# A change to a kernel

A Trainium2 kernel in Tile. Each change is traced through the code before it is run; then its result is given, and at the end why.

## The inputs

From the reference program:

~~~python
kernel_name = 'mk_decoder_postln_d1_seqx_r2_1d0daa'
~~~

The reference program's inputs, by name, type and shape:

~~~text
x: float32 [8, 224, 512]
ctx_768: float32 [8, 750, 384]
L0_attn_norm_w: float32 [512]
L0_attn_Wq: float32 [512, 1024]
L0_attn_Wkv: float32 [512, 2048]
L0_attn_Wo: float32 [1024, 512]
L0_attn_q_gamma: float32 [16, 64]
L0_attn_k_gamma: float32 [16, 64]
L0_xattn_Wq: float32 [512, 1024]
L0_xattn_Wk: float32 [384, 1024]
L0_xattn_Wv: float32 [384, 1024]
L0_xattn_Wo: float32 [1024, 512]
L0_xattn_bo: float32 [512]
L0_ffn_w_gate: float32 [2048, 512]
L0_ffn_w_up: float32 [2048, 512]
L0_ffn_w_down: float32 [512, 2048]
~~~

## The kernel

This version passes the check below. Parts that the changes do not touch are left out, as marked.

~~~python
from contextlib import ExitStack
import concourse.bass as bass
import concourse.tile as tile
from concourse import mybir
from concourse._compat import with_exitstack
from concourse.masks import make_identity
F32 = mybir.dt.float32
BF16 = mybir.dt.bfloat16
AF = mybir.ActivationFunctionType
ALU = mybir.AluOpType
AX = mybir.AxisListType
PSUM = bass.MemoryType.PSUM
ENGINES = {
    mybir.EngineType.PE,
    mybir.EngineType.DVE,
    mybir.EngineType.Activation,
    mybir.EngineType.Pool,
}
B, S, DIM = 8, 224, 512
SC, CD = 750, 384
HEADS, DH = 16, 64
INNER = HEADS * DH
HID = 2048
P = 128
Q32 = 32
KEYS = ((0, P), (P, S - P))
NT = len(KEYS)
NX = B * S // P
KD = DIM // P
KC = CD // P
NPAIR = HEADS // 2
CT = 125
NCT = SC // CT
HALF = SC // 2
QH = 4
NCHUNK = 4
CHUNK = DIM * HID // P // NCHUNK
PIECE = 1024
SOFTCLAMP = 50.0
SCALE = DH**-0.5
RMS_EPS = 1.1920928955078125e-07
LN_EPS = 1e-5
CLIP = 1e-5
ROUND = 12582912.0
@with_exitstack
def decoder_block(ctx: ExitStack, tc: tile.TileContext, a: dict, out: bass.AP):
    nc = tc.nc
    const = ctx.enter_context(tc.tile_pool(name="const", bufs=1))
    resid = ctx.enter_context(tc.tile_pool(name="resid", bufs=1))
    wpool = ctx.enter_context(tc.tile_pool(name="weights", bufs=4))
    stat = ctx.enter_context(tc.tile_pool(name="stat", bufs=4))
    x = [resid.tile([P, DIM], F32, name=f"x{i}") for i in range(NX)]
    x_in = a["x"].rearrange("b s d -> (b s) d")
    x_out = out.rearrange("b s d -> (b s) d")
    def load_x(i):
        nc.sync.dma_start(out=x[i], in_=x_in[i * P : (i + 1) * P, :])
    def load_w(name, k, n, part=0):
        w = wpool.tile([P, k, n], F32, tag="w", name=name)
        src = a[name][:, part * n : (part + 1) * n].rearrange("(k p) n -> p k n", p=P)
        for c in range(0, n, 512):
            nc.sync.dma_start(out=w[:, :, c : c + 512], in_=src[:, :, c : c + 512])
        return w
    ws = [wpool.tile([P, KD, INNER], F32, tag="w", name=n) for n in ("wq", "wk", "wv")]
    def load_cols(j, c0, c1):
        name, at = (("attn_Wq", 0), ("attn_Wkv", 0), ("attn_Wkv", INNER))[j]
        src = a[name].rearrange("(k p) n -> p k n", p=P)
        nc.sync.dma_start(out=ws[j][:, :, c0:c1], in_=src[:, :, at + c0 : at + c1])
    norm_w = const.tile([P, KD, 1], F32, name="norm_w")
    nc.sync.dma_start(out=norm_w[:, :, 0], in_=a["norm_w"])
    load_x(0)
    load_cols(0, 0, P)
# ... lines 72 to 74 left out
    gam = const.tile([P, 2, NPAIR, 1], F32, name="gam")
    nc.sync.dma_start(out=gam[:, 0, :, 0], in_=a["q_gamma"])
    nc.sync.dma_start(out=gam[:, 1, :, 0], in_=a["k_gamma"])
    load_cols(2, 0, 512)
    for cols in ((P, 2 * P), (2 * P, INNER)):
        for j in range(2):
            load_cols(j, *cols)
    for i in range(4, NX // 2):
        load_x(i)
    load_cols(2, 512, INNER)
    wq, wk, wv = ws
    for i in range(NX // 2, NX):
        load_x(i)
    wo = load_w("attn_Wo", INNER // P, DIM)
    ident = const.tile([P, P], F32, name="ident")
    make_identity(nc, ident)
    ident16 = const.tile([P, P], BF16, name="ident16")
    nc.vector.tensor_copy(ident16, ident)
    mhalf = const.tile([P, 1], F32, name="mhalf")
    nc.gpsimd.memset(mhalf, -0.5)
    ones = const.tile([P, P], F32, name="ones")
    nc.gpsimd.memset(ones, 1.0)
    gscale = const.tile([P, 2, NPAIR, 1], F32, name="gscale")
    def rsqrt(y, v):
        nc.gpsimd.tensor_tensor(
            y, v, mhalf.to_broadcast([P, v.shape[-1]]), ALU.pow
        )
    def statistics(y, mv, ve):
        st = stat.tile([P, 6], F32, name="ln_st")
        nc.vector.bn_stats(st, y)
        nc.vector.bn_aggr(mv, st)
        nc.vector.tensor_scalar(ve, mv[:, 1:2], LN_EPS, None, ALU.add)
    def layernorm(tiles):
        n = len(tiles)
        mv = stat.tile([P, n, 2], F32, tag=f"ln_mv{n}", name="ln_mv")
        ve = stat.tile([P, n, 1], F32, tag=f"ln_ve{n}", name="ln_ve")
        rs = stat.tile([P, n, 1], F32, tag=f"ln_rs{n}", name="ln_rs")
        for j, i in enumerate(tiles):
            statistics(x[i], mv[:, j, :], ve[:, j, :])
        rsqrt(rs[:, :, 0], ve[:, :, 0])
        def scale():
            for j, i in enumerate(tiles):
                nc.vector.tensor_scalar(
                    x[i], x[i], mv[:, j, 0:1], rs[:, j, :], ALU.subtract, ALU.mult
                )
        return scale
    def pieces(i):
        at = i * P
        while at < (i + 1) * P:
            b = at // S
            n = min((i + 1) * P, (b + 1) * S) - at
            yield b, at - b * S, at - i * P, n
            at += n
# ... lines 128 to 130 left out
    completes = [range(S * b // P, S * (b + 1) // P) for b in range(B)]
    def key_pieces(i):
        for b, c, at, n in pieces(i):
            while n:
                kt = c // P
                row = c % P
                m = min([n, P - row] + [64 if s == 64 else 32 for s in (row, at) if s])
                yield b, kt, row, at, m
                c, at, n = c + m, at + m, n - m
    def project_out(ps, oT, w, i, name, pairs=(0, NPAIR), mm=None):
        if pairs[0] == 0:
            mm = ps.tile([P, DIM], F32, tag="mm", name=name)
# ... lines 143 to 155 left out
    G = 2 * S
    NG = B // 2
    NS = NG * NPAIR
    NB = S // Q32
    TAIL = G % P
# ... lines 161 to 163 left out
    with tc.tile_pool(name="a_sb", bufs=2) as sb, tc.tile_pool(
        name="a_mm", bufs=3, space=PSUM
    ) as ps_mm, tc.tile_pool(name="a_sc", bufs=2, space=PSUM) as ps_sc, tc.tile_pool(
        name="a_ov", bufs=1, space=PSUM
    ) as ps_ov, tc.manual_schedule(engines=ENGINES):
        xnT = sb.tile([P, KD, 2 * G], F32, name="xnT", bufs=1)
        rms = stat.tile([P, NX], F32, name="rms", bufs=1)
        rms_rs = stat.tile([P, NX], F32, name="rms_rs", bufs=1)
        trs, mms = {}, {}
        xn, qk, sq_qk, inv, v, oT, rcs = {}, {}, {}, {}, {}, {}, {}
        prs = [sb.tile([P, 2, NT, S], F32, name=f"pr{i}", bufs=1) for i in range(2)]
        for pr in prs:
            nc.gpsimd.memset(pr[KEYS[1][1] :, :, 1], 0.0)
        def square(i):
            sq = sb.tile([P, DIM], F32, name="sq_x", bufs=1)
            nc.scalar.activation(sq, x[i], AF.Square, accum_out=rms[:, i : i + 1])
        def rms_norms(i0, i1):
            r = rms[:, i0:i1]
            nc.vector.tensor_scalar(r, r, 1.0 / DIM, RMS_EPS, ALU.mult, ALU.add)
            rsqrt(rms_rs[:, i0:i1], r)
        def scale_x(i, eng=None):
            xn[i] = sb.tile([P, DIM], F32, name="xn")
            rs = rms_rs[:, i : i + 1]
            if eng is None:
                nc.scalar.activation(xn[i], x[i], AF.Identity, scale=rs)
            else:
                eng.tensor_scalar(xn[i], x[i], rs, None, ALU.mult)
        def transpose_xn(i):
            y = xn.pop(i)
            trs[i] = tr = ps_mm.tile([P, KD, P], F32, tag="mm", name="tr_x")
            for k in range(KD):
                nc.tensor.transpose(tr[:, k, :], y[:, k * P : (k + 1) * P], ident)
        def copy_xn(i):
            c = i * P % (2 * G)
            nc.vector.tensor_tensor(
                xnT[:, :, c : c + P], trs.pop(i), norm_w.to_broadcast([P, KD, P]),
                ALU.mult,
            )
        def project_qk(m):
            for w in range(2):
                block_qk(m, w, (0, G))
        def block_qk(m, w, cols):
            g, hp = divmod(m, NPAIR)
            c0, c1 = cols
            if (w, c0) == (0, 0):
                qk[m] = sb.tile([P, 2, G], F32, name="qk", bufs=3)
                sq_qk[m] = sb.tile([P, 2, G], F32, name="sq_qk")
            if c0 == 0:
                mms[w] = ps_mm.tile([P, G], F32, tag="mm", name="mm_qk")
# ... lines 213 to 224 left out
        def head_norms(m):
            quarter = sb.tile([P, 4 * NB], F32, name="nm_q", bufs=1)
# ... lines 227 to 230 left out
            other = sb.tile([P, 4 * NB], F32, name="nm_o", bufs=1)
# ... lines 232 to 238 left out
            inv[m] = sb.tile([P, 2, 2 * NB, 1], F32, name="nm_i")
            rsqrt(inv[m].rearrange("p w b o -> p (w b o)"), quarter)
        def scale_qk(m):
            rb, r = sq_qk.pop(m), inv.pop(m)
            for w in range(2):
                nc.vector.transpose(rb[:, w], r[:, w].to_broadcast([P, 2 * NB, Q32]))
            for w in range(2):
                nc.vector.scalar_tensor_tensor(
                    qk[m][:, w], qk[m][:, w], gscale[:, w, m % NPAIR, :], rb[:, w],
                    ALU.mult, ALU.mult,
                )
        def project_v(i, c):
            mm = ps_mm.tile([P, 512], F32, tag="mm", name="mm_v")
# ... lines 252 to 260 left out
            for b, kt, row, at, n in key_pieces(i):
                if (b, c) not in v:
                    v[b, c] = sb.tile([P, NT, 512], F32, name="v", bufs=6)
                nc.scalar.copy(v[b, c][row : row + n, kt, :], mm[at : at + n, :])
        def self_scores(m):
            qT, kT = qk[m][:, 0], qk[m][:, 1]
            scs = []
            for u in range(2):
                sc = ps_sc.tile([P, 2, 512], F32, name="sc_a")
# ... lines 270 to 291 left out
        def inverse_sums(m):
            quarter = sb.tile([P, 2, 2, NB, NT, P // Q32], F32, name="sm_q", bufs=1)
# ... lines 294 to 305 left out
            tot = sb.tile([Q32, 2, 2, NB], F32, name="sm_t", bufs=1)
# ... lines 307 to 310 left out
            isum = sb.tile([P, 2, 2 * NB, 1], F32, name="sm_i", bufs=1)
# ... lines 312 to 320 left out
            rcs[m] = sb.tile([P, 2, S], F32, name="rc_a", bufs=1)
# ... lines 322 to 328 left out
        def self_values(m):
            g, hp = divmod(m, NPAIR)
            ov = ps_ov.tile([P, 2, 256], F32, name="ov_a")
            for u in range(2):
                vt, pr = v[2 * g + u, hp // 4], prs[u]
                for kt, (_, n) in enumerate(KEYS):
                    for j in range(2):
                        h0, c = j * DH, (2 * hp + j) % 8 * DH
                        nc.tensor.matmul(
                            ov[h0 : h0 + DH, u, :S],
                            lhsT=vt[:n, kt, c : c + DH],
                            rhs=pr[:n, j, kt, :],
                            start=(kt == 0),
                            stop=(kt == NT - 1),
                        )
            oT[m] = sb.tile([P, 2, S], F32, name="oT", bufs=14)
            nc.vector.tensor_tensor(oT[m], ov[:, :, :S], rcs.pop(m), ALU.mult)
            if g % 2 == 0:
                if hp == 0:
                    tails[g] = sb.tile([P, NPAIR, TAIL], F32, name="oT_tail", bufs=1)
                nc.gpsimd.tensor_copy(tails[g][:, hp, :], oT[m][:, 1, S - TAIL :])
        def self_output(g, i, hp0=0, hp1=NPAIR):
            if hp0 == 0:
                outs[i] = ps_mm.tile([P, DIM], F32, tag="mm", name="mm_o")
            mm = outs[i]
            at = i * P - g * G
            for hp in range(hp0, hp1):
                o = oT[g * NPAIR + hp].rearrange("p u q -> p (u q)")
                if at < 0:
                    parts = ((0, tails[g - 1][:, hp, :]), (TAIL, o[:, : P - TAIL]))
                else:
                    parts = ((0, o[:, at : at + P]),)
                for row, lhsT in parts:
                    nc.tensor.matmul(
                        mm[row : row + lhsT.shape[-1], :],
                        lhsT=lhsT,
                        rhs=wo[:, hp, :],
                        start=(hp == 0),
                        stop=(hp == NPAIR - 1),
                    )
            if hp1 < NPAIR:
                return
            nc.vector.tensor_tensor(x[i], mm, x[i], ALU.add)
            due.append(i)
        tails, outs, due, scales = {}, {}, [], []
        for i in range(4):
            square(i)
        rms_norms(0, 1)
# ... lines 377 to 392 left out
        block_qk(0, 1, (0, G))
        nc.vector.tensor_scalar(gscale, gam, 1.0, DH**0.5, ALU.add, ALU.mult)
        head_norms(0)
        project_v(0, 0)
# ... lines 397 to 403 left out
        for m in range(NS):
            g, hp = divmod(m, NPAIR)
            if m > 0:
                self_values(m - 1)
            self_scores(m)
            for i in due:
                scales.append(layernorm([i]))
            due.clear()
            if m + 1 < NS:
                scale_qk(m + 1)
            if m + 2 < NS:
                project_qk(m + 2)
            sums = inverse_sums(m)
            next(sums)
            if m + 2 < NS:
                head_norms(m + 2)
            c = 1 - hp // 4
            tiles = opened[g + hp // 4] if g + hp // 4 < NG else ()
            if hp % 4 < len(tiles):
                project_v(tiles[hp % 4], c)
            for _ in sums:
                pass
            for f in scales:
                f()
            scales.clear()
            ahead = opened[g + 1] if g + 1 < NG else ()
            if 2 <= hp < 2 + len(ahead):
                transpose_xn(ahead[hp - 2])
                copy_xn(ahead[hp - 2])
            if hp in out_at[g]:
                self_output(g - 1, closed[g - 1][out_at[g].index(hp)])
            if hp == 0:
                for i in ahead:
                    square(i)
                if ahead:
                    rms_norms(ahead[0], ahead[-1] + 1)
            if 1 <= hp < 1 + len(ahead):
                scale_x(ahead[hp - 1])
            if m == NS - 3:
                xwk = load_w("xattn_Wk", KC, INNER)
                xwq = load_w("xattn_Wq", KD, INNER)
                xwv = load_w("xattn_Wv", KC, INNER)
        last = closed[NG - 1]
        for i in last[:2]:
            self_output(NG - 1, i, 0, NPAIR - 1)
        self_values(NS - 1)
        for i in last[:2]:
            self_output(NG - 1, i, NPAIR - 1)
        for i in last[2:]:
            self_output(NG - 1, i)
        for i in due:
            layernorm([i])()
    wmean = const.tile([P, 3], F32, name="wmean")
    wscale = const.tile([P, 3], F32, name="wscale")
    parts = const.tile([P, 3, NCHUNK], F32, name="w_parts")
    dram = ctx.enter_context(tc.tile_pool(name="dram", bufs=1, space=bass.MemoryType.DRAM))
    ternary = [dram.tile([P, NCHUNK, CHUNK], BF16, name=f"tern{i}") for i in range(3)]
    wdeq = const.tile([P, 3], F32, name="wdeq")
    rounder = const.tile([P, 1], F32, name="rounder")
    nc.vector.memset(rounder, ROUND)
    unrounder = const.tile([P, 1], F32, name="unrounder")
    nc.vector.memset(unrounder, -ROUND)
    ln_mv = const.tile([P, NX, 2], F32, name="ln_mvs")
    ln_ve = const.tile([P, NX, 1], F32, name="ln_ves")
    ln_rs = const.tile([P, NX, 1], F32, name="ln_rss")
    x_mx = const.tile([P, NX, 1], F32, name="x_mx")
    x_qs = const.tile([P, NX, 1], F32, name="x_qs")
    x_deq = const.tile([P, NX, 2], F32, name="x_deq")
    quant = ctx.enter_context(tc.tile_pool(name="quant", bufs=1, reuse_waits="tile"))
    xqTs = {}
    def roots(i0, i1):
        rsqrt(ln_rs[:, i0:i1, 0], ln_ve[:, i0:i1, 0])
    def normalise_x(i):
        nc.vector.tensor_scalar(
            x[i], x[i], ln_mv[:, i, 0:1], ln_rs[:, i, :], ALU.subtract, ALU.mult
        )
        nc.vector.tensor_reduce(
            x_mx[:, i, :], x[i], AX.X, ALU.max, apply_absolute_value=True
        )
    def row_scale(qs, mx):
        nc.vector.tensor_scalar(mx, mx, CLIP, None, ALU.max)
        nc.vector.reciprocal(qs, mx)
        nc.vector.tensor_scalar(qs, qs, 127.0, None, ALU.mult)
    def row_scales(i0, i1):
        mx = x_mx[:, i0:i1, 0]
        row_scale(x_qs[:, i0:i1, 0], mx)
        for j in range(2):
            nc.vector.tensor_scalar(
                x_deq[:, i0:i1, j], mx, wdeq[:, j : j + 1], None, ALU.mult
            )
    def quantise_x(i):
        r = quant.tile([P, DIM], F32, name="xq_r")
        nc.scalar.activation(r, x[i], AF.Identity, bias=rounder, scale=x_qs[:, i, :])
        q = quant.tile([P, DIM], BF16, name="xq_q")
        nc.scalar.activation(q, r, AF.Identity, bias=unrounder)
        xqTs[i] = quant.tile([P, KD, P], BF16, name="xqT", bufs=3)
        nc.sync.dma_start_transpose(out=xqTs[i], in_=q)
    with tc.tile_pool(name="c_sb", bufs=2, reuse_waits="tile") as sb, tc.tile_pool(
        name="c_mm", bufs=7, space=PSUM, reuse_waits="tile"
    ) as ps_mm, tc.tile_pool(
        name="c_ov", bufs=1, space=PSUM, reuse_waits="tile"
    ) as ps_ov, tc.manual_schedule(engines=ENGINES):
        def load_context(b):
            cT = sb.tile([P, KC, SC], F32, name="cT", bufs=1)
            nc.sync.dma_start(
                out=cT, in_=a["ctxT"][b].rearrange("(k p) s -> p k s", p=P)
            )
            return cT
        cT = load_context(0)
        xwo = load_w("xattn_Wo", INNER // P, DIM)
        bo = sb.tile([P, DIM], F32, name="bo", bufs=1)
        nc.sync.dma_start(out=bo, in_=a["xattn_bo"].partition_broadcast(P))
        stage = sb.tile([P, 2, CHUNK], F32, name="w_stage", bufs=1)
        oT = sb.tile([P, NPAIR, 2 * S], F32, name="coT", bufs=1)
        mx = sb.tile([P, 2, S], F32, name="cmx", bufs=1)
        nc.vector.memset(mx, -3.0e38)
        csm = sb.tile([P, 2, S], F32, name="csm", bufs=1)
        nc.vector.memset(csm, 0.0)
        xT = {}
        def stage_chunk(i, c, s):
            name = ("w_gateT", "w_upT", "w_downT")[i]
            kk = (HID // P if i == 2 else KD) // NCHUNK
            nc.sync.dma_start(
                out=stage[:, s, :].rearrange("p (k n) -> p k n", k=kk),
                in_=a[name].rearrange("(k p) n -> p k n", p=P)[:, c * kk : (c + 1) * kk, :],
            )
        def weight_sum(i, c, s):
            nc.scalar.activation(
                stage[:, s, :], stage[:, s, :], AF.Abs, accum_out=parts[:, i, c : c + 1]
            )
        def weight_means():
            tot = ps_mm.tile([P, 3, NCHUNK], F32, tag="mm", name="w_tot")
            nc.tensor.matmul(
                tot.rearrange("p i c -> p (i c)"),
                lhsT=ones,
                rhs=parts.rearrange("p i c -> p (i c)"),
                start=True,
                stop=True,
            )
            nc.vector.tensor_reduce(wmean, tot, AX.X, ALU.add)
            nc.vector.tensor_scalar(
                wmean, wmean, 1.0 / (DIM * HID), CLIP, ALU.mult, ALU.max
            )
            nc.vector.reciprocal(wscale, wmean)
            nc.vector.tensor_scalar(wdeq, wmean, 1.0 / 127.0, None, ALU.mult)
        def weight_round(i, c, s, h):
            piece = stage[:, s, h * PIECE : (h + 1) * PIECE]
            nc.scalar.activation(
                piece, piece, AF.Identity, bias=rounder, scale=wscale[:, i : i + 1]
            )
            return lambda: nc.vector.tensor_scalar(
                piece, piece, ROUND - 1.0, ROUND + 1.0, ALU.max, ALU.min
            )
        def weight_store(i, c, s, h):
            piece = stage[:, s, h * PIECE : (h + 1) * PIECE]
            w = sb.tile([P, PIECE], BF16, name="w_t", bufs=1)
            nc.scalar.activation(w, piece, AF.Identity, bias=unrounder)
            nc.sync.dma_start(
                out=ternary[i][:, c, h * PIECE : (h + 1) * PIECE], in_=w
            )
        def load_ternary(i, k, n):
            w = wpool.tile([P, k, n], BF16, tag="w", name=f"ternary{i}")
            nc.sync.dma_start(
                out=w.rearrange("p k n -> p (k n)"),
                in_=ternary[i].rearrange("p c n -> p (c n)"),
            )
            return w
        def weight_steps():
            chunks = [(i, c) for i in range(3) for c in range(NCHUNK)]
            stage_chunk(*chunks[0], 0)
            for n, (i, c) in enumerate(chunks):
                yield
                if n + 1 < len(chunks):
                    stage_chunk(*chunks[n + 1], (n + 1) % 2)
                weight_sum(i, c, n % 2)
            yield
            stage_chunk(*chunks[0], 0)
            weight_means()
            before = None
            for n, (i, c) in enumerate(chunks):
                for h in range(CHUNK // PIECE):
                    yield
                    if before:
                        weight_store(*before)
                    if h == 0 and n + 1 < len(chunks):
                        stage_chunk(*chunks[n + 1], (n + 1) % 2)
                    before = (i, c, n % 2, h)
                    late.append(weight_round(*before))
            yield
            weight_store(*before)
        def transpose_x(b):
            for i in needs[b]:
                tr = ps_mm.tile([P, KD, P], F32, tag="mm", name="tr_x1")
                for k in range(KD):
                    nc.tensor.transpose(
                        tr[:, k, :], x[i][:, k * P : (k + 1) * P], ident
                    )
                for pb, c, at, n in pieces(i):
                    if pb not in xT:
                        xT[pb] = sb.tile([P, KD, S], F32, name="xT")
                    nc.scalar.copy(xT[pb][:, :, c : c + n], tr[:, :, at : at + n])
        VN = QH * DH
        def values(cT, g, v, half):
            for c0, n in ((3 * half, 2), (3 * half + 2, 1)):
                mm = ps_mm.tile([CT, 2, VN], F32, tag="mm", name="mm_v")
                for i in range(n):
                    c = c0 + i
                    for k in range(KC):
                        nc.tensor.matmul(
                            mm[:, i, :],
                            lhsT=cT[:, k, c * CT : (c + 1) * CT],
                            rhs=xwv[:, k, g * VN : (g + 1) * VN],
                            start=(k == 0),
                            stop=(k == KC - 1),
                        )
                nc.scalar.copy(v[:, c0 : c0 + n, :], mm[:, 0:n, :])
        def keys(cT, hp, kT, c):
            mm = ps_mm.tile([P, HALF], F32, tag="mm", name="mm_k")
            for k in range(KC):
                nc.tensor.matmul(
                    mm,
                    lhsT=xwk[:, k, hp * P : (hp + 1) * P],
                    rhs=cT[:, k, c * HALF : (c + 1) * HALF],
                    start=(k == 0),
                    stop=(k == KC - 1),
                )
            nc.scalar.copy(kT[:, c * HALF : (c + 1) * HALF], mm)
        def queries(xT, hp):
            qT = sb.tile([P, S], F32, name="cqT")
            mm = ps_mm.tile([P, S], F32, tag="mm", name="mm_q")
            for k in range(KD):
                nc.tensor.matmul(
                    mm,
                    lhsT=xwq[:, k, hp * P : (hp + 1) * P],
                    rhs=xT[:, k, :],
                    start=(k == 0),
                    stop=(k == KD - 1),
                )
            nc.vector.tensor_scalar(qT, mm, SCALE, None, ALU.mult)
            return qT
        def scores(kT, qT):
            pT = sb.tile([CT, 2, NCT, S], F32, name="cpT")
            m2 = sb.tile([CT, 2, 2, S], F32, name="cm2", bufs=1)
            for c2 in range(NCT // 2):
                sc = [
                    ps_mm.tile([CT, 2, S], F32, tag="mm", name=f"sc_c{j}")
                    for j in range(2)
                ]
                for i in range(2):
                    ct = 2 * c2 + i
                    for j in range(2):
                        h0 = j * DH
                        nc.tensor.matmul(
                            sc[j][:, i, :],
                            lhsT=kT[h0 : h0 + DH, ct * CT : (ct + 1) * CT],
                            rhs=qT[h0 : h0 + DH, :],
                            start=True,
                            stop=True,
                        )
                for j in range(2):
                    nc.scalar.copy(pT[:, j, 2 * c2 : 2 * c2 + 2, :], sc[j])
                    if c2 > 0:
                        nc.vector.tensor_tensor(
                            m2[:, j], sc[j], pT[:, j, 0:2, :] if c2 == 1 else m2[:, j],
                            ALU.max,
                        )
            nc.vector.tensor_tensor(
                mx[:CT], m2[:, :, 0, :], m2[:, :, 1, :], ALU.max
            )
            return pT
        def across(first, last):
            kinds = slice(1 if last else 0, 1 if first else 2)
            quarter = sb.tile([P, 2, 2 * NB], F32, name="mx_r", bufs=1)
            for k, y, op in ((0, mx, ALU.max), (1, csm, ALU.add))[kinds]:
                nc.vector.tensor_reduce(
                    quarter[:, k], y.rearrange("p j (b c) -> p (j b) c", c=Q32), AX.X, op,
                    apply_transpose=True,
                )
            side = sb.tile([Q32, 2, 2 * NB, P // Q32], F32, name="mx_s", bufs=1)
            for g in range(P // Q32):
                nc.vector.tensor_copy(
                    side[:, kinds, :, g], quarter[g * Q32 : (g + 1) * Q32, kinds]
                )
            res = sb.tile([P, 4, NB, 1], F32, name="mx_n")
            if not last:
                nc.vector.tensor_reduce(
                    res[:Q32, 1:3, :, 0].rearrange("p j b -> p (j b)"), side[:, 0], AX.X,
                    ALU.max, negate=True,
                )
            if not first:
                tot = sb.tile([Q32, 2, NB], F32, name="mx_t", bufs=1)
                nc.vector.tensor_reduce(
                    tot.rearrange("p j b -> p (j b)"), side[:, 1], AX.X, ALU.add
                )
                nc.vector.reciprocal(res[:Q32, 0:4:3, :, 0], tot)
            for g in range(1, P // Q32):
                lo, hi = (0, 3) if g == 1 else (1, 4)
                if first:
                    lo, hi = 1, 3
                elif last:
                    lo, hi = (0, 1) if g == 1 else (3, 4)
                own = slice(lo, hi)
                nc.vector.tensor_copy(
                    res[g * Q32 : (g + 1) * Q32, own, :, 0], res[:Q32, own, :, 0]
                )
            return res
        def negated_maxima(res):
            nm = ps_mm.tile([P, 2, S], F32, tag="mm", name="mx_b")
            nc.vector.transpose(
                nm.rearrange("p j q -> p (j q)"),
                res[:, 1:3].rearrange("p j b o -> p (j b) o").to_broadcast([P, 2 * NB, Q32]),
            )
            return nm
        def exponentials(pT, nm):
            psum = csm[:CT]
            for j in range(2):
                nc.vector.tensor_tensor(
                    pT[:, j],
                    pT[:, j],
                    nm[:CT, j]
                    .rearrange("p (o q) -> p o q", o=1)
                    .to_broadcast([CT, NCT, S]),
                    ALU.add,
                )
                nc.scalar.activation(pT[:, j], pT[:, j], AF.Exp)
                half = sb.tile([CT, NCT // 2, S], F32, name="csh", bufs=1)
                nc.gpsimd.tensor_tensor(half, pT[:, j, 0:3], pT[:, j, 3:6], ALU.add)
                nc.gpsimd.tensor_tensor(psum[:, j], half[:, 0], half[:, 1], ALU.add)
                nc.gpsimd.tensor_tensor(psum[:, j], psum[:, j], half[:, 2], ALU.add)
        def weighted(hp, pT, v):
            ov = ps_ov.tile([P, S], F32, name="ov_c")
            for ct in range(NCT):
                for j in range(2):
                    h0, hq = j * DH, (2 * hp + j) % QH
                    nc.tensor.matmul(
                        ov[h0 : h0 + DH, :],
                        lhsT=v[:, ct, hq * DH : (hq + 1) * DH],
                        rhs=pT[:, j, ct, :],
                        start=(ct == 0),
                        stop=(ct == NCT - 1),
                    )
            return ov
        def normalise(b, hp, ov, res):
            rc = sb.tile([P, S], F32, name="rc_c", bufs=1)
            for j in range(2):
                half = slice(j * DH, (j + 1) * DH)
                nc.vector.transpose(
                    rc[half], res[half, 3 * j].to_broadcast([DH, NB, Q32])
                )
            c = b % 2 * S
            nc.vector.tensor_tensor(oT[:, hp, c : c + S], ov, rc, ALU.mult)
        def cross_project(i, k0, k1):
            outs[i] = project_out(
                ps_mm, oT, xwo, i, "mm_co", (k0, k1), outs.get(i)
            )
        def cross_add(i):
            nc.gpsimd.tensor_tensor(x[i], x[i], bo, ALU.add)
            nc.vector.tensor_tensor(x[i], outs.pop(i), x[i], ALU.add)
            statistics(x[i], ln_mv[:, i, :], ln_ve[:, i, :])
        def cross_finish(i):
            cross_project(i, 0, NPAIR)
            cross_add(i)
        norm_at = {}
        for n, i0, i1 in ((4 * NPAIR + 2, 0, 7), (7 * NPAIR + 1, 7, NX - 3)):
            norm_at[n] = (roots, i0, i1)
            for i in range(i0, i1):
                norm_at[n + 1 + i - i0] = (normalise_x, i)
            norm_at[n + 1 + i1 - i0] = (row_scales, i0, i1)
        norm_at[6 * NPAIR] = (quantise_x, 0)
        norm_at[6 * NPAIR + 1] = (quantise_x, 1)
        units = [(b, hp) for b in range(B) for hp in range(NPAIR)]
        steps = weight_steps()
        kq, vs, outs = {}, {}, {}
        late = []
        def half_values(n):
            g = (n + 1) // 2
            if g < len(units) // 2:
                if (n + 1) % 2 == 0:
                    vs[g] = sb.tile([CT, NCT, VN], F32, name="cv")
                values(cT, g % (NPAIR // 2), vs[g], (n + 1) % 2)
        END_U = len(units) - 1
        for n in range(-1, len(units)):
            if n >= 0:
                b, hp = units[n]
                pT = scores(*kq.pop(n))
                res = across(n == 0, False)
                nm = negated_maxima(res)
                norm = norm_at.get(n)
                if norm is None or norm[0] is not roots:
                    next(steps, None)
            if n >= 1:
                ov = weighted(units[n - 1][1], got, vs[(n - 1) // 2])
            if n < END_U:
                nb, nhp = units[n + 1]
                if nhp == 0:
                    transpose_x(nb)
                kT = sb.tile([P, SC], F32, name="ckT")
                keys(cT, nhp, kT, 0)
            if n >= 0:
                exponentials(pT, nm)
                got = pT
            if n < END_U:
                keys(cT, nhp, kT, 1)
                kq[n + 1] = (kT, queries(xT[nb], nhp))
            if n >= 1:
                normalise(*units[n - 1], ov, res)
            if n < END_U:
                half_values(n)
                if nhp == NPAIR - 1 and nb + 1 < B:
                    cT = load_context(nb + 1)
            for f in late:
                f()
            late.clear()
            if n >= 0 and norm is not None:
                norm[0](*norm[1:])
            if n >= 1 and units[n - 1][1] == NPAIR - 1:
                for i in completes[units[n - 1][0]]:
                    if i != NX - 3:
                        cross_finish(i)
            if n == END_U - 1:
                wg = load_ternary(0, KD, HID)
                wu = load_ternary(1, KD, HID)
                wd = load_ternary(2, HID // P, DIM)
        cross_finish(NX - 3)
        cross_project(NX - 2, 0, NPAIR - 1)
        ov = weighted(units[END_U][1], got, vs[END_U // 2])
        normalise(*units[END_U], ov, across(False, True))
        cross_project(NX - 1, 0, NPAIR - 1)
        for i in (NX - 2, NX - 1):
            cross_project(i, NPAIR - 1, NPAIR)
            cross_add(i)
    with tc.tile_pool(name="f_sb", bufs=2, reuse_waits="tile") as sb, tc.tile_pool(
        name="f_mm", bufs=6, space=PSUM, reuse_waits="tile"
    ) as ps_mm, tc.tile_pool(
        name="f_dn", bufs=2, space=PSUM, reuse_waits="tile"
    ) as ps_dn, tc.manual_schedule(engines=ENGINES):
        hs, mhs, hqs, dns, deqs = {}, {}, {}, {}, {}
        NC = HID // 512
        END = NX - 1
        def gate_up(i, c):
            if c == 0:
                hs[i] = sb.tile([P, HID], F32, name="h")
                mhs[i] = stat.tile([P, NC], F32, name="mh_c")
            cols = slice(c * 512, (c + 1) * 512)
            acc = []
            for w in (wg, wu):
                mm = ps_mm.tile([P, 512], F32, tag="mm", name="mm_f")
                for k in range(KD):
                    nc.tensor.matmul(
                        mm,
                        lhsT=xqTs[i][:, k, :],
# ... lines 855 to 859 left out
            gate = sb.tile([P, 512], F32, name="gate", bufs=3)
# ... lines 861 to 869 left out
        def scale_h(i):
            mh = stat.tile([P, 1], F32, name="mh")
            nc.vector.tensor_reduce(
                mh, mhs[i] if i == END else hs[i], AX.X, ALU.max,
                apply_absolute_value=True,
            )
            qs = stat.tile([P, 1], F32, name="qs")
            row_scale(qs, mh)
            deq = stat.tile([P, 1], F32, name="deq2", bufs=6)
            nc.vector.tensor_scalar(deq, wdeq[:, 2:3], mh, None, ALU.mult)
            deqs[i] = qs, deq
        HALF_H = HID // 2
        def round_h(i):
            h, (qs, _) = hs[i], deqs[i]
            q = hqs[i] = sb.tile([P, HID], BF16, name="hq_q")
# ... lines 885 to 894 left out
        def quantise_h(i):
            h, q = hs.pop(i), hqs[i]
            nc.vector.tensor_scalar(
                q[:, HALF_H:], h[:, HALF_H:], ROUND, 127.0, ALU.subtract, ALU.min
            )
            hqT = sb.tile([P, HID // P, P], BF16, name="hqT", bufs=4)
            nc.sync.dma_start_transpose(out=hqT, in_=q)
            hqs[i] = hqT
        def quantise_end():
            h, (qs, _) = hs[END], deqs[END]
            q = hqs[END] = sb.tile([P, HID], BF16, name="hq_q")
# ... lines 906 to 915 left out
        def transpose_end():
            q = hqs[END]
            hqs[END] = hqT = sb.tile([P, HID // P, P], BF16, name="hqT", bufs=4)
            for g in range(2):
                tr = ps_mm.tile([P, 8, P], BF16, tag="mm", name="tr_hq")
                for j in range(8):
                    k = 8 * g + j
                    nc.tensor.transpose(tr[:, j, :], q[:, k * P : (k + 1) * P], ident16)
                nc.scalar.copy(hqT[:, 8 * g : 8 * g + 8, :], tr)
        def contract(i):
            hqT = hqs.pop(i)
            dns[i] = ps_dn.tile([P, DIM], F32, name="dn")
            for k in range(HID // P):
                nc.tensor.matmul(
                    dns[i],
                    lhsT=hqT[:, k, :],
                    rhs=wd[:, k, :],
                    start=(k == 0),
                    stop=(k == HID // P - 1),
                )
        groups = ((0, 6), (6, 9), (9, 12), (12, END), (END, NX))
        ready = []
        def add(i):
            _, deq = deqs.pop(i)
            nc.vector.scalar_tensor_tensor(
                x[i], dns.pop(i), deq, x[i], ALU.mult, ALU.add
            )
            statistics(x[i], ln_mv[:, i, :], ln_ve[:, i, :])
            for i0, i1 in groups:
                if i == i1 - 1:
                    roots(i0, i1)
                    ready.extend(range(i0, i1))
        def store(eng, n):
            for i in ready[:n]:
                eng.tensor_scalar(
                    x[i], x[i], ln_mv[:, i, 0:1], ln_rs[:, i, :], ALU.subtract, ALU.mult
                )
                nc.sync.dma_start(out=x_out[i * P : (i + 1) * P, :], in_=x[i])
            del ready[:n]
        LAG = 3
# ... lines 956 to 990 left out
):
# ... lines 992 to 994 left out
    def by_partition(v):
        return np.asarray(v).reshape(-1, P).T
# ... lines 997 to 1016 left out
    aps = {
        n: nc.dram_tensor(n, v.shape, mybir.dt.from_np(v.dtype), kind="ExternalInput").ap()
        for n, v in arrays.items()
    }
    out = nc.dram_tensor("out", (B, S, DIM), F32, kind="ExternalOutput").ap()
# ... lines 1022 to 1026 left out
~~~

## The check

Each version is built for the chip and then run in the instruction-level simulator with its race detector on. The run must end, and the outputs must be finite and agree with the reference within bounds. A version can fail by a data race, a semaphore race, a deadlock, NaN or inf, wrong values, a read of memory that it has not written, or a refusal by the build. The simulator fills memory that was never written with NaN and refuses most reads of bytes that still belong to an earlier tile. Tile gives a tile its slot at its first write; tiles of one tag take their slots in the order in which the code first writes them, while other ready work may be reordered; a deadlock over slots is found when the kernel is built.

## Change 1, to the kernel above

~~~diff
--- before.py
+++ after.py
@@ -1,4 +1,5 @@
 from contextlib import ExitStack
+from functools import partial
 import concourse.bass as bass
 import concourse.tile as tile
 from concourse import mybir
@@ -32,6 +33,7 @@
 CT = 125
 NCT = SC // CT
 HALF = SC // 2
+NSUM = 5
 QH = 4
 NCHUNK = 4
 CHUNK = DIM * HID // P // NCHUNK
@@ -85,7 +87,42 @@
     wq, wk, wv = ws
     for i in range(NX // 2, NX):
         load_x(i)
-    wo = load_w("attn_Wo", INNER // P, DIM)
+    dram = ctx.enter_context(tc.tile_pool(name="dram", bufs=1, space=bass.MemoryType.DRAM))
+    room = wpool.tile([P, KD * INNER], F32, tag="w", name="w_room")
+    sums_w = dram.tile([P, 2, NPAIR // 2, NSUM, P], F32, name="w_sums")
+    def room_load(j):
+        src = a[("xattn_Wk", "xattn_Wv")[j]].rearrange("(k p) n -> p k n", p=P)
+        nc.sync.dma_start(
+            out=room[:, : KC * INNER].rearrange("p (k n) -> p k n", k=KC), in_=src
+        )
+    def room_sums(j):
+        blk = room[:, : KC * INNER].rearrange("p (k g c n) -> p k c g n", k=KC, c=2, n=P)
+        o1, o2 = (
+            room[:, KC * INNER + i * 512 : KC * INNER + (i + 1) * 512].rearrange(
+                "p (g n) -> p g n", n=P
+            )
+            for i in range(2)
+        )
+        b = lambda k, c: blk[:, k, c]
+        sub = lambda y, p, q: nc.gpsimd.tensor_tensor(y, p, q, ALU.subtract)
+        sub(o1, b(0, 1), b(0, 0))
+        yield
+        sub(b(0, 1), b(1, 1), b(0, 1))
+        yield
+        sub(o2, b(1, 1), o1)
+        yield
+        sub(b(1, 0), b(1, 0), o2)
+        yield
+        sub(b(2, 1), b(2, 0), b(2, 1))
+        for i, y in enumerate((o1, o2, b(0, 1), b(1, 0), b(2, 1))):
+            nc.sync.dma_start(out=sums_w[:, j, :, i, :], in_=y)
+        yield
+    room_load(0)
+    room_steps = room_sums(0), room_sums(1)
+    wo = room.rearrange("p (k n) -> p k n", k=INNER // P)
+    def load_wo():
+        src = a["attn_Wo"].rearrange("(k p) n -> p k n", p=P)
+        nc.sync.dma_start(out=wo, in_=src)
     ident = const.tile([P, P], F32, name="ident")
     make_identity(nc, ident)
     ident16 = const.tile([P, P], BF16, name="ident16")
@@ -370,6 +407,36 @@
                 return
             nc.vector.tensor_tensor(x[i], mm, x[i], ALU.add)
             due.append(i)
+        ctx_even = xw = None
+        CTX = KC * SC + 4 * HALF
+        contexts = {}
+        def open_context(b, t):
+            contexts[b] = (
+                t[:, : KC * SC].rearrange("p (k r s) -> p k r s", k=KC, r=2),
+                t[:, KC * SC :].rearrange("p (i s) -> p i s", i=4),
+            )
+        def load_context(b):
+            nc.sync.dma_start(
+                out=contexts[b][0].rearrange("p k r s -> p k (r s)"),
+                in_=a["ctxT"][b].rearrange("(k p) s -> p k s", p=P),
+            )
+        def sum_context(b, i):
+            c, s = contexts[b]
+            y, p, q, op = (
+                (s[:, 0], c[:, 0, 1], c[:, 1, 1], ALU.add),
+                (s[:, 1], s[:, 0], c[:, 0, 0], ALU.subtract),
+                (s[:, 2], c[:, 0, 0], c[:, 0, 1], ALU.subtract),
+                (s[:, 3], c[:, 1, 0], s[:, 1], ALU.subtract),
+            )[i]
+            nc.gpsimd.tensor_tensor(y, p, q, op)
+        def load_blocks(j, g):
+            src = a[("xattn_Wk", "xattn_Wv")[j]].rearrange("(k p) n -> p k n", p=P)
+            c = 2 * g * P
+            nc.sync.dma_start(out=xw[:, j, 0:KC], in_=src[:, :, c : c + P])
+            nc.sync.dma_start(
+                out=xw[:, j, KC : KC + 2], in_=src[:, 1:KC, c + P : c + 2 * P]
+            )
+            nc.sync.dma_start(out=xw[:, j, KC + 2 :], in_=sums_w[:, j, g])
         tails, outs, due, scales = {}, {}, [], []
         for i in range(4):
             square(i)
@@ -439,10 +506,26 @@
                     rms_norms(ahead[0], ahead[-1] + 1)
             if 1 <= hp < 1 + len(ahead):
                 scale_x(ahead[hp - 1])
+            for _ in range({0: 2, 1: 3, 3: 2, 4: 3}.get(m, 0)):
+                next(room_steps[m // 3])
+            if m == 1:
+                room_load(1)
+            if m == 4:
+                load_wo()
             if m == NS - 3:
-                xwk = load_w("xattn_Wk", KC, INNER)
-                xwq = load_w("xattn_Wq", KD, INNER)
-                xwv = load_w("xattn_Wv", KC, INNER)
+                xw = wpool.tile([P, 2, KC + 2 + NSUM, P], F32, tag="w", name="xw")
+                xwq = wpool.tile([P, KD, INNER], F32, tag="w", name="xattn_Wq")
+                ctx_even = wpool.tile([P, CTX], F32, tag="w", name="ctx_even")
+                open_context(0, ctx_even)
+                load_context(0)
+                load_blocks(0, 0)
+                nc.sync.dma_start(
+                    out=xwq, in_=a["xattn_Wq"].rearrange("(k p) n -> p k n", p=P)
+                )
+                load_blocks(1, 0)
+            if m == NS - 1:
+                for i in range(4):
+                    sum_context(0, i)
         last = closed[NG - 1]
         for i in last[:2]:
             self_output(NG - 1, i, 0, NPAIR - 1)
@@ -456,7 +539,6 @@
     wmean = const.tile([P, 3], F32, name="wmean")
     wscale = const.tile([P, 3], F32, name="wscale")
     parts = const.tile([P, 3, NCHUNK], F32, name="w_parts")
-    dram = ctx.enter_context(tc.tile_pool(name="dram", bufs=1, space=bass.MemoryType.DRAM))
     ternary = [dram.tile([P, NCHUNK, CHUNK], BF16, name=f"tern{i}") for i in range(3)]
     wdeq = const.tile([P, 3], F32, name="wdeq")
     rounder = const.tile([P, 1], F32, name="rounder")
@@ -503,14 +585,11 @@
     ) as ps_mm, tc.tile_pool(
         name="c_ov", bufs=1, space=PSUM, reuse_waits="tile"
     ) as ps_ov, tc.manual_schedule(engines=ENGINES):
-        def load_context(b):
-            cT = sb.tile([P, KC, SC], F32, name="cT", bufs=1)
-            nc.sync.dma_start(
-                out=cT, in_=a["ctxT"][b].rearrange("(k p) s -> p k s", p=P)
-            )
-            return cT
-        cT = load_context(0)
+        ctx_odd = sb.tile([P, CTX], F32, name="ctx_odd", bufs=1)
+        for b in range(1, B):
+            open_context(b, (ctx_even, ctx_odd)[b % 2])
         xwo = load_w("xattn_Wo", INNER // P, DIM)
+        load_context(1)
         bo = sb.tile([P, DIM], F32, name="bo", bufs=1)
         nc.sync.dma_start(out=bo, in_=a["xattn_bo"].partition_broadcast(P))
         stage = sb.tile([P, 2, CHUNK], F32, name="w_stage", bufs=1)
@@ -575,7 +654,7 @@
                 yield
                 if n + 1 < len(chunks):
                     stage_chunk(*chunks[n + 1], (n + 1) % 2)
-                weight_sum(i, c, n % 2)
+                acts.append(partial(weight_sum, i, c, n % 2))
             yield
             stage_chunk(*chunks[0], 0)
             weight_means()
@@ -588,7 +667,7 @@
                     if h == 0 and n + 1 < len(chunks):
                         stage_chunk(*chunks[n + 1], (n + 1) % 2)
                     before = (i, c, n % 2, h)
-                    late.append(weight_round(*before))
+                    acts.append(lambda at=before: late.append(weight_round(*at)))
             yield
             weight_store(*before)
         def transpose_x(b):
@@ -603,31 +682,60 @@
                         xT[pb] = sb.tile([P, KD, S], F32, name="xT")
                     nc.scalar.copy(xT[pb][:, :, c : c + n], tr[:, :, at : at + n])
         VN = QH * DH
-        def values(cT, g, v, half):
-            for c0, n in ((3 * half, 2), (3 * half + 2, 1)):
-                mm = ps_mm.tile([CT, 2, VN], F32, tag="mm", name="mm_v")
-                for i in range(n):
-                    c = c0 + i
-                    for k in range(KC):
-                        nc.tensor.matmul(
-                            mm[:, i, :],
-                            lhsT=cT[:, k, c * CT : (c + 1) * CT],
-                            rhs=xwv[:, k, g * VN : (g + 1) * VN],
-                            start=(k == 0),
-                            stop=(k == KC - 1),
-                        )
-                nc.scalar.copy(v[:, c0 : c0 + n, :], mm[:, 0:n, :])
-        def keys(cT, hp, kT, c):
-            mm = ps_mm.tile([P, HALF], F32, tag="mm", name="mm_k")
-            for k in range(KC):
+        def half_products(b, j, product, dest):
+            (a11, a21), (a12, a22), (a13, a23) = (
+                [contexts[b][0][:, k, r] for r in range(2)] for k in range(KC)
+            )
+            s1, s2, s3, s4 = (contexts[b][1][:, i] for i in range(4))
+            b11, b21, b31, b22, b32, t1, t2, t3, t4n, dif = (
+                xw[:, j, i] for i in range(KC + 2 + NSUM)
+            )
+            c11, c12, c21, c22 = (dest(r, c) for r in range(2) for c in range(2))
+            part = lambda name: sb.tile([P, HALF + 9], F32, name=name, bufs=1)
+            like = lambda t: shaped(t, j)
+            m1, u2, u4 = (like(part(n)) for n in ("cm1", "cu2", "cu4"))
+            acc = [
+                like(ps_mm.tile([P, 512], F32, tag="mm", name=f"{'kv'[j]}_{n}"))
+                for n in ("x", "z", "w")
+            ]
+            x_, z_, w_ = acc
+            product(x_, a11, b11, True)
+            nc.scalar.copy(m1, x_)
+            product(z_, a12, b21, True)
+            product(z_, a13, b31, False)
+            nc.scalar.copy(c11, z_)
+            product(x_, s2, t2, False)
+            nc.scalar.copy(u2, x_)
+            product(w_, s3, t3, True)
+            product(w_, a23, b32, False)
+            nc.scalar.copy(c22, w_)
+            product(x_, s1, t1, False)
+            nc.scalar.copy(u4, x_)
+            nc.gpsimd.tensor_tensor(c11, c11, m1, ALU.add)
+            nc.gpsimd.tensor_tensor(c22, c22, u4, ALU.add)
+            yield
+            product(w_, a22, t4n, False)
+            product(w_, a23, dif, False)
+            nc.vector.tensor_tensor(c21, w_, u2, ALU.add)
+            product(x_, s4, b22, False)
+            product(x_, a13, b32, False)
+            yield
+            nc.scalar.copy(c12, x_)
+            yield
+        def shaped(t, j):
+            if j == 0:
+                return t[:, :HALF]
+            return t[:CT, : NCT // 2 * P].rearrange("p (t n) -> p t n", n=P)
+        def key_product(mm, c, w, start):
+            nc.tensor.matmul(
+                mm, lhsT=w, rhs=c, start=start, stop=True, skip_group_check=True
+            )
+        def value_product(mm, c, w, start):
+            for t in range(NCT // 2):
                 nc.tensor.matmul(
-                    mm,
-                    lhsT=xwk[:, k, hp * P : (hp + 1) * P],
-                    rhs=cT[:, k, c * HALF : (c + 1) * HALF],
-                    start=(k == 0),
-                    stop=(k == KC - 1),
-                )
-            nc.scalar.copy(kT[:, c * HALF : (c + 1) * HALF], mm)
+                    mm[:, t, :], lhsT=c[:, t * CT : (t + 1) * CT], rhs=w,
+                    start=start and t == 0, stop=True, skip_group_check=True,
+                )
         def queries(xT, hp):
             qT = sb.tile([P, S], F32, name="cqT")
             mm = ps_mm.tile([P, S], F32, tag="mm", name="mm_q")
@@ -639,7 +747,7 @@
                     start=(k == 0),
                     stop=(k == KD - 1),
                 )
-            nc.vector.tensor_scalar(qT, mm, SCALE, None, ALU.mult)
+            nc.scalar.activation(qT, mm, AF.Identity, scale=SCALE)
             return qT
         def scores(kT, qT):
             pT = sb.tile([CT, 2, NCT, S], F32, name="cpT")
@@ -774,52 +882,76 @@
         units = [(b, hp) for b in range(B) for hp in range(NPAIR)]
         steps = weight_steps()
         kq, vs, outs = {}, {}, {}
-        late = []
-        def half_values(n):
-            g = (n + 1) // 2
-            if g < len(units) // 2:
-                if (n + 1) % 2 == 0:
-                    vs[g] = sb.tile([CT, NCT, VN], F32, name="cv")
-                values(cT, g % (NPAIR // 2), vs[g], (n + 1) % 2)
+        late, acts, spare = [], [], []
+        def turn_products(n):
+            if n % 2:
+                d = (n + 1) // 2
+                if d >= len(units) // 2:
+                    return iter(())
+                kT = sb.tile([P, 2, SC], F32, name="ckT", bufs=1)
+                for i in range(2):
+                    kq[n + 1 + i] = kT[:, i]
+                return half_products(
+                    units[n + 1][0], 0, key_product,
+                    lambda r, c: kT[:, c, r * HALF : (r + 1) * HALF],
+                )
+            v = vs[n // 2] = sb.tile([CT, NCT, VN], F32, name="cv", bufs=1)
+            return half_products(
+                units[n][0], 1, value_product,
+                lambda r, c: v[
+                    :, r * NCT // 2 : (r + 1) * NCT // 2, c * P : (c + 1) * P
+                ],
+            )
+        VN = QH * DH
         END_U = len(units) - 1
+        qTs = {}
+        transpose_x(0)
         for n in range(-1, len(units)):
             if n >= 0:
                 b, hp = units[n]
-                pT = scores(*kq.pop(n))
+                pT = scores(kq.pop(n), qTs.pop(n))
                 res = across(n == 0, False)
                 nm = negated_maxima(res)
                 norm = norm_at.get(n)
-                if norm is None or norm[0] is not roots:
+                if hp != NPAIR - 2 and (norm is None or norm[0] is not roots):
                     next(steps, None)
+                if hp == NPAIR - 2 and b + 1 < B:
+                    transpose_x(b + 1)
             if n >= 1:
                 ov = weighted(units[n - 1][1], got, vs[(n - 1) // 2])
+            products = turn_products(n)
+            next(products, None)
+            for f in acts:
+                f()
+            acts.clear()
             if n < END_U:
                 nb, nhp = units[n + 1]
-                if nhp == 0:
-                    transpose_x(nb)
-                kT = sb.tile([P, SC], F32, name="ckT")
-                keys(cT, nhp, kT, 0)
+                qTs[n + 1] = queries(xT[nb], nhp)
+            next(products, None)
             if n >= 0:
                 exponentials(pT, nm)
                 got = pT
-            if n < END_U:
-                keys(cT, nhp, kT, 1)
-                kq[n + 1] = (kT, queries(xT[nb], nhp))
+            next(products, None)
             if n >= 1:
                 normalise(*units[n - 1], ov, res)
-            if n < END_U:
-                half_values(n)
-                if nhp == NPAIR - 1 and nb + 1 < B:
-                    cT = load_context(nb + 1)
+            if n < END_U - 1:
+                d = (n + 1) // 2 + 1
+                if d < len(units) // 2:
+                    load_blocks((n + 1) % 2, d % (NPAIR // 2))
+            if n >= 0:
+                if hp == NPAIR - 2 and b + 2 < B:
+                    load_context(b + 2)
+                if 2 <= hp < 6 and b + 1 < B:
+                    sum_context(b + 1, hp - 2)
             for f in late:
                 f()
             late.clear()
             if n >= 0 and norm is not None:
                 norm[0](*norm[1:])
             if n >= 1 and units[n - 1][1] == NPAIR - 1:
-                for i in completes[units[n - 1][0]]:
-                    if i != NX - 3:
-                        cross_finish(i)
+                spare.extend(i for i in completes[units[n - 1][0]] if i != NX - 3)
+            if spare:
+                cross_finish(spare.pop(0))
             if n == END_U - 1:
                 wg = load_ternary(0, KD, HID)
                 wu = load_ternary(1, KD, HID)
~~~

### Trace

1. The hunks, in diff order.
   - Import and constant: `partial` and `NSUM = 5` are added.
   - Top level: `wo` becomes a view of a "w" tile `room`. `room_load` and `room_sums` build weight differences on Pool and store them in the DRAM tile `sums_w`. `load_wo` is deferred.
   - Phase A helpers: `ctx_even`, `open_context`, `load_context`, `sum_context` and `load_blocks` are added. The loop gains the room steps. `xw`, `xwq` and `ctx_even` replace the three weight tiles.
   - Cross phase pools: `cT` goes and `ctx_odd` comes. `weight_sum` and `weight_round` are deferred through `acts`.
   - `half_products` replaces `values` and `keys`, with three "mm" banks, `cm1`, `cu2`, `cu4`, and `ckT` and `cv` at `bufs=1`. The query scaling moves to ScalarE.
   - Unit loop: `transpose_x` moves to `hp == NPAIR - 2`. Queries, block loads, context loads and `spare` are re-timed.

2. Is the algebra right? `room_sums` gives t1 = b12-b11, t3 = b22-b12, t2 = b22-t1, t4n = b21-t2, dif = b31-b32, stored in that name order t1, t2, t3, t4n, dif. `xw` holds 3 + 2 + 5 = 10 blocks, matching the unpacking.
   - The context sums are s1 = a21+a22, s2 = s1-a11, s3 = a11-a21, s4 = a12-s2.
   - `x_` runs through m1, u2 = m1+s2t2, u4 = u2+s1t1, then adds s4b22 + a13b32, which is c12.
   - c11 = z+m1. c22 = s3t3+a23b32+u4. c21 = s3t3+a23b32+a22t4n+a23dif+u2, whose third column term is a23b31. All four are correct.

3. Are the PSUM flags right for values? Only t = 0 has `start`. The Trainium skill's PSUM page says that such a matmul clears the written bits of the whole bank over its quadrants. The t = 1 and t = 2 columns are therefore overwritten first and accumulated afterwards. 125 rows touch all four quadrants, and 3*128 = 384 columns fit a 512-column bank. Intermediate copies read the bank under Tile's dependencies. This closes.

4. Room timing. `{0: 2, 1: 3, 3: 2, 4: 3}` gives five `next` calls for each generator, and each has five yields. `room_load(1)` comes after the fifth step at m = 1, and `load_wo` after m = 4. The first `self_output` needs g >= 1, so m >= 8. `sums_w` is written by m = 4 and read from m = NS-3 = 29. Closed.

5. Context and block timing.
   - Keys of pair d are made at odd n = 2d-1, values at n = 2d. `load_blocks((n + 1) % 2, ...)` at n = -1 loads key block 1, at n = 0 value block 1, at n = 59 key block 31 % 4 = 3, at n = 60 value block 3. Each follows the last read of its half of `xw`.
   - `load_context(b + 2)` at hp 6 follows the batch's last values at n = 8b+6. The sums of b+1 come at hp 2 to 5, before its keys at n = 8b+7. Closed.

6. `ckT` and `cv` with one buffer. At n = 1, `scores` reads `kT[:, 1]` before the new `kT` is written. At n = 2, `weighted` for unit 1 reads `vs[0]` before `vs[1]` is written. At n = 62, values 31 are written, and they are read at n = 63 and after the loop. Every reader is issued ahead of the replacing writer, so these two do not block.

7. SBUF in the cross phase, growth: `ctx_odd` 15000 + parts 4608 - `cT` 9000 - one `cv` 6144 = +4464 bytes; `ckT` stays at 6000. Summed with 32-byte padding:
   - cross pool: 15008 ctx_odd + 2048 bo + 16384 stage + 14336 coT + 3584 cmx and csm + 2048 w_t + 7168 xT + 1792 cqT + 21504 cpT + 3584 cm2 + 896 small reductions + 2688 csh + 6144 cv + 6016 ckT + 4608 parts + 896 rc_c = 108704;
   - residual 28672, weights 65536, quant 6144, const about 2208, stat about 1216.

   The total is about 212480, against about 212,800. It fits by about 350 bytes on the printed tiles. A further 3584-byte `xT` would not.

8. The moved transpose. `xT[pb] = sb.tile([P, KD, S], F32, name="xT")` takes the pool's `bufs=2`. `transpose_x(0)` handles tiles 0 and 1. Tile 1 covers rows 128 to 255, so both `xT[0]` and `xT[1]` are opened, and both slots are taken. Batch 1 is rows 224 to 447. It needs tile 3, rows 384 to 511, whose rows from 448 belong to batch 2. The loop `for pb, c, at, n in pieces(i)` therefore opens `xT[2]` within `transpose_x(1)`. The list `needs` is left out, but batch 1's queries at n = 7 cannot be complete without tile 3.

9. Is `xT[0]` finished by then? `transpose_x(b + 1)` now runs at hp = 6, that is n = 6. Later in that same iteration, `qTs[n + 1] = queries(xT[nb], nhp)` has units[7] = (0, 7), so it reads `xT[0]`. In the old code the call stood under `nhp == 0`, at n = 7, when unit 7's queries had been issued at n = 6. The move puts the write of `xT[2]` ahead of the last reader of the slot it must reuse.

10. Does this block?
   - `nc.scalar.copy(xT[pb]...)` for `xT[2]` waits for the slot of `xT[0]`, which is released only after unit 7's query matmuls.
   - The block is under `tc.manual_schedule(engines=ENGINES)`, and both PE and Activation are in that set, so the written order is taken to hold on each.
   - Behind the blocked copy on ScalarE stands `nc.scalar.copy(m1, x_)`. On PE, `product(x_, s2, t2, False)` must wait for that copy because it rewrites the same bank, and the query matmuls stand behind that product.
   - So copy `xT[2]` waits for queries 7, queries 7 wait for product s2t2, that waits for copy m1, and that waits for copy `xT[2]`. The cycle is closed.
   - A reordering of ScalarE's copies past the blocked one would open it.

11. Remaining places.
   - `spare` finishes tile 10 at n = 56, before `roots(7, 11)` at n = 57; tiles 5 and 6 finish at n = 32 and 33, before n = 34.
   - The weight steps need 39 `next` calls. 64 - 8 - 2 = 54 are available.
   - `load_ternary` at n = 62 follows the last reads of `xw`, `xwq` and `ctx_even`.
   - Pool touches only SBUF in the new adds.

12. The arithmetic, the block rotation and the space hold. The one fault is the slot cycle over `xT` at n = 6, certain if the engines keep the written order. The forecast is a deadlock found at the build. The remaining doubt is whether the scheduler may let other ScalarE work pass the waiting copy.

Verdict before the run: it deadlocks (chance of passing: 17 in 100).

### Result

The version deadlocked.

~~~text
DeadlockException: Deadlock detected!
Tile xT_4264 (needed by I-4265, InstTensorCopy from kernel.py::683) is waiting for a slot of tag 'xT' (without tag= or offset=, a tile's tag is its name) of pool 'c_sb' (bufs=2); all of that tag's slots are held by xT_3406, xT_3414.
If the tiles on a line above must be live at the same time, raise bufs= for their tag or give some of them another tag.
  line 1154, in kernel: with tile.TileContext(nc) as tc:
~~~

## Trying a fix

Steps 9 and 10 found it: `xT_4264`, first written by I-4265 at kernel.py::683, is xT[2]; holders `xT_3406` and `xT_3414` are xT[0] and xT[1], of bufs=2. The transpose must follow unit 7's queries; another buffer would not fit step 7's total.

~~~diff
--- before.py
+++ after.py
@@ -914,7 +914,7 @@
                 nm = negated_maxima(res)
                 norm = norm_at.get(n)
-                if hp != NPAIR - 2 and (norm is None or norm[0] is not roots):
+                if hp != NPAIR - 1 and (norm is None or norm[0] is not roots):
                     next(steps, None)
-                if hp == NPAIR - 2 and b + 1 < B:
+                if hp == NPAIR - 1 and b + 1 < B:
                     transpose_x(b + 1)
             if n >= 1:
~~~

At n = 8b+7 the queries of unit 8b+7 are already issued, so the old slot can be released; the queries of unit 8b+8 still come later in the same iteration. Even opening xT[4] and xT[5] at n = 31 finds two dead holders. The weight steps still have 54 calls for 39. The remaining doubt is the narrow SBUF margin of about 350 bytes, or a fault the deadlock hid. Chance of passing: 77 in 100.

The patched version passed the check.

The run confirms that writing the transposes after the queries of the batch's last unit cures the fault, though the patched version was not run on a chip. It gives up the change's early call at `NPAIR - 2`. Moving the skip of `next(steps, None)` along with it keeps the 54 calls; no run tested that line alone. The n = 31 argument rests on the left-out `needs`.

## Why change 1 failed

The rule is the check's: a tile takes its slot at its first write, and a full tag gives one up only after the last use of a tile that holds it. So that last use must be able to run before the new first write. The earlier kernel had the same two slots, but called `transpose_x(nb)` at `nhp == 0`, when the old batch's last queries had been issued one iteration before.

On a chip. The build stops while the instructions are being ordered, so no program exists and nothing reaches a chip.

The trace in hindsight. The forecast was right. Steps 8 and 9 decided it and hold, as does step 10's wait for the slot of `xT[0]`. The recount agrees on the 4464-byte growth, the 39 weight steps against 54, and the algebra. The first result settles the doubt kept in steps 10 and 12: no reordering let the slot be freed. Step 10's exact chain through `m1` stays likely, since the message gives only the slot and its holders. The pass shows that the tiles fit, but not step 7's exact total. Step 8 rested on the left-out `needs`, step 4 on the left-out `out_at`, and step 10's written order on the name `manual_schedule`.

To carry over. When a change moves the call that opens a new tile of a tag earlier in a loop, count the tiles of that tag already live and check that the last reader of the one to be replaced is still written before the new first write, or can run without waiting on it. A tile that straddles two batches can open one more than the call's index suggests.
